# A change to a kernel

A Trainium2 kernel in raw Bass. Each change is traced through the code before it is run; then its result is given, and at the end why.

## The inputs

From the reference program:

~~~python
kernel_name = 'mk_hybrid_d1_jaxref_r4_fb9d23'
~~~

The reference program's inputs, by name, type and shape:

~~~text
L0_attn_a_u: float32 [2, 2048, 256]
L0_attn_a_A_diag: float32 [256]
L0_attn_a_Bmat: float32 [256, 256]
L0_attn_a_Cmat: float32 [256, 256]
L0_attn_a_Dmat: float32 [256, 256]
L0_attn_a_h0: float32 [256]
L0_attn_a_ln_gamma: float32 [256]
L0_attn_a_ln_beta: float32 [256]
L0_attn_b_w_kv_down: float32 [256, 128]
L0_attn_b_w_kv_up: float32 [128, 2048]
L0_attn_b_w_q: float32 [256, 1024]
L0_attn_b_w_out: float32 [1024, 256]
L0_ffn_W_r: float32 [256, 256]
L0_ffn_W_k: float32 [256, 256]
L0_ffn_W_v: float32 [256, 256]
L0_ffn_mu_r: float32 [256]
L0_ffn_mu_k: float32 [256]
~~~

## The kernel

This version passes the check below. Parts that the changes do not touch are left out, as marked.

~~~python
from contextlib import ExitStack
import concourse.bass as bass
from concourse import mybir
ALU = mybir.AluOpType
ACT = mybir.ActivationFunctionType
AX = mybir.AxisListType
F32 = mybir.dt.float32
F32R = mybir.dt.float32r
BF16 = mybir.dt.bfloat16
P = 128
NB, T, C = 2, 2048, 256
CH = C // P
BLK = 512
NBLK = T // BLK
TPB = BLK // P
NT = T // P
NBL = NB * NBLK
NH, DH = 16, 64
NPAIR = NH // 2
RANK = 128
EPS = 1e-5
CLAMP = 1e6
MASKED = -3.0e38
WQKV = 2 * P + P + P
WPC = WQKV + C
NPROB = 4
NQ = 4
NKS, NVS = 7, 6
LEAD = 20
NDEN, QUAD = 8, 32
MIX = [(1, 0), (1, 1), (0, 0), (0, 1)]
UNITS = [(b, p, j) for b in range(NB) for p in range(NPAIR) for j in range(NBLK)]
NU = len(UNITS)
STATS_BEFORE = {(0, 1, 0): 1, (1, 2, 0): 0}
class Waits:
    def __init__(self, engine):
        self.engine, self.seen = engine, {}
    def wait_ge(self, sem, value):
        if value > self.seen.get(sem.name, 0):
            self.seen[sem.name] = value
            self.engine.wait_ge(sem, value)
def terms(a, b):
    return [(a[0], b[0]), (a[0], b[1]), (a[1], b[0])]
class Plan:
    def __init__(self):
        self.tasks, self.bank = [], {}
        self.normal, self.stats, self.roots, self.acc = {}, {}, {}, {}
        self.n_normal = self.n_stats = self.n_roots = self.n_acc = self.step = self.turn = 0
        self.count = [0] * 8
        self.in_steps, self.done, self.chores = False, set(), []
# ... lines 51 to 56 left out
        self.freed = [None] * 8
        self.phases()
    def take(self, task, *groups):
        entries = []
        for g in groups:
            free = [self.freed[b] for b in g if self.freed[b]]
            self.count[g[0]] += 1
            mark = (g[0], self.count[g[0]])
            for b in g:
                self.freed[b] = mark
            entries.append((g, free, mark))
        self.bank[task] = entries
    def any_bank(self, n):
        out = [((self.turn + i) % 8,) for i in range(n)]
        self.turn += n
        return out
    def one_bank(self):
        if self.in_steps:
            return (7,)
        self.turn += 1
        return ((7, 0, 1, 2, 3)[self.turn % 5],)
    def add(self, *task):
        kind = task[0]
        self.tasks.append(task)
        self.normal[task] = self.n_normal
        self.kinds[kind] = self.kinds.get(kind, 0) + 1
        self.nth[task] = self.kinds[kind]
        if kind in ("ssm_normal", "turn_normal"):
            self.n_normal += TPB
        elif kind in ("ssm_front", "turn"):
            self.take(task, *self.any_bank(CH))
        elif kind in ("tail_norm", "att_normal"):
            self.n_normal += 2
        elif kind in ("ssm_states", "ssm_output", "update"):
            self.take(task, *self.any_bank(2))
        elif kind == "products":
            self.take(task, *self.any_bank(4))
        elif kind in ("x_stats", "g_stats"):
            self.stats[task] = self.n_stats
            self.n_stats += 1
        elif kind == "inverse_std":
            self.n_roots += 1
            self.roots[task] = self.n_roots
        elif kind in ("query", "key", "value", "turn_max", "latent", "denominators", "turn_tiles", "project"):
            self.take(task, self.one_bank())
        elif kind == "maximum":
            self.take(task, (5, 6))
        elif kind == "score":
            n = 2 * (self.step_of[task[1:]] % 2)
            if task[2] >= TPB * UNITS[task[1]][2]:
                self.masked[task[1:]] = len(self.masked) + 1
            self.take(task, (n,), (n + 1,))
        elif kind == "accumulate":
            _, idx, t = task
            x0 = P * max(0, t - TPB * UNITS[idx][2])
            if t:
                self.n_acc += 2 if t == 1 and x0 else 1
            self.acc[idx, t] = self.n_acc
    def seq_stats(self, b, parts):
        out = []
        for i in range(parts):
            piece = [("x_stats", "seq", b, k) for k in range(b * NT + i * NT // parts, b * NT + (i + 1) * NT // parts)]
            if i == parts - 1:
                piece.append(("inverse_std", "seq", b, b * NT, (b + 1) * NT))
            out.append(piece)
        return out
    def add_all(self, tasks):
        for task in tasks:
            self.add(*task)
    def phases(self):
        self.first_layers()
        self.attention()
        self.freed = [None] * 8
        self.channel("b", self.mixer_stats(1, 3, 2))
    def mixer_stats(self, b, version, parts):
        return [[(*t, version) for t in piece] for piece in self.seq_stats(b, parts)]
    def first_layers(self):
        def stats(*blocks):
            for k in range(blocks[0] * TPB, (blocks[-1] + 1) * TPB):
                self.add("x_stats", "ssm", 0, k, 0)
            self.add("inverse_std", "ssm", blocks[0], blocks[0] * TPB, (blocks[-1] + 1) * TPB, 0)
        stats(0)
        self.add("ssm_normal", 0)
        self.add("ssm_front", 0)
        self.add("ssm_setup")
        stats(*range(1, NBLK))
        self.add("ssm_normal", 1)
        self.add("ssm_front", 1)
        self.add("mixer_weights", "a")
        for k in range(NBL + 4):
            tail, mixed, updated = k - 1, k - 2, k - 3
            if k < NBL:
                self.add("ssm_states", k)
            if 0 <= mixed < NBL:
                self.add("turn_normal", "a", mixed)
            if 0 <= updated < NBL:
                self.add("update", "a", updated)
            if 0 <= mixed < NBL:
                self.add("turn", "a", mixed)
                self.add("mix_tokens", "a", mixed)
            if 0 <= tail < NBL:
                self.add("tail_norm", tail * TPB)
                self.add("tail_norm", tail * TPB + 2)
            if k == 0:
                stats(*range(NBLK, NBL))
            if k + 2 < NBL:
                self.add("ssm_normal", k + 2)
            if k < NBL:
                self.add("ssm_output", k)
            if k + 2 < NBL:
                self.add("ssm_front", k + 2)
            if 0 <= tail < NBL:
                self.add("tail_add", tail * TPB)
                self.add("tail_add", tail * TPB + 2)
            if 0 <= mixed < NBL:
                self.add("products", "a", mixed)
                self.add("square", "a", mixed)
            for n in range(tail * TPB, (tail + 1) * TPB):
                if 0 <= tail < NBL:
                    self.add("x_stats", "seq", tail // NBLK, n, 1)
            for n in range(k * TPB, (k + 1) * TPB):
                if k < NBL:
                    self.add("g_stats", n)
            if k <= NBL:
                self.add("inverse_std", "round", k, max(0, tail) * TPB, min(k + 1, NBL) * TPB, 0)
            if 0 <= k - 4 < NBLK:
                for n in range((k - 4) * TPB, (k - 3) * TPB):
                    self.add("x_stats", "seq", 0, n, 2)
            if k - 4 == NBLK - 1:
                self.add("inverse_std", "seq", 0, 0, NT, 2)
    def channel(self, w, between):
        between = between + [[]] * (NBL + 1 - len(between))
        self.add("channel_start", w)
        self.add("mixer_weights", w)
        for i in range(2):
            self.add("turn_normal", w, i)
            self.add("turn", w, i)
        self.add("turn_normal", w, 2)
        for i in range(NBL + 1):
            if i == 0:
                self.add("mix_tokens", w, 0)
            if i + 1 < NBL:
                self.add("mix_tokens", w, i + 1)
            if i < NBL:
                self.add("products", w, i)
                self.add("square", w, i)
            for piece in between[i]:
                self.add_all(piece if isinstance(piece, list) else [piece])
            if i + 2 < NBL:
                self.add("turn", w, i + 2)
            if i + 3 < NBL:
                self.add("turn_normal", w, i + 3)
            if i:
                self.add("update", w, i - 1)
    def need(self, *task):
        if task in self.done:
            return
        self.done.add(task)
        kind = task[0]
        if kind == "turn_tiles":
            _, b, t = task
            if b:
                self.need("query", self.unit_of(b - 1, NPAIR - 1, t // TPB))
            self.need("att_normal", b, t)
        elif kind == "latent":
            _, b, j = task
            if b:
                self.need("key", self.unit_of(b - 1, NPAIR - 1, j))
                self.need("value", self.unit_of(b - 1, NPAIR - 1, j))
            for t in range(j * TPB, (j + 1) * TPB, 2):
                self.need("turn_tiles", b, t)
        elif kind in ("query", "key", "value"):
            b, p, j = UNITS[task[1]]
            self.need("latent", b, j)
            self.need("load_pair", b * NPAIR + p)
            while chores := [x for x in self.chores if x[0] == "pair_lo"]:
                self.chore(chores[0])
            if kind == "query" and task[1] >= NQ:
                assert ("score", task[1] - NQ, TPB * (UNITS[task[1] - NQ][2] + 1) - 1) in self.done
        elif kind == "maximum":
            _, idx, c, t = task
            self.need("query", idx)
            self.need("key", idx - UNITS[idx][2] + c)
        elif kind == "load_pair" and task[1] >= 2:
            assert all((k, (task[1] - 1) * NBLK - 1) in self.done for k in ("query", "key", "value"))
        elif kind == "load_out" and task[1] >= 2:
            assert ("project", (task[1] - 1) * NBLK - 1, 1) in self.done
        elif kind == "project":
            assert ("load_out", UNITS[task[1]][0] * NPAIR + UNITS[task[1]][1]) in self.done
        elif kind == "minus_max" and task[1]:
            self.need("turn_max", task[1] - 1)
        elif kind == "turn_max":
            idx = task[1]
            assert ("minus_max", idx) in self.done
        elif kind == "score":
            self.need("turn_max", task[1])
        elif kind == "take_out" and task[1] >= 2:
            assert ("two_parts", task[1] - 2) in self.done
        elif kind == "two_parts" and task[1]:
            assert ("project", task[1] - 1, 1) in self.done
        elif kind == "weigh":
            _, idx, t = task
            self.need("value", idx - UNITS[idx][2] + t // TPB)
        self.add(*task)
        if kind == "turn_tiles" and task[2] + 2 < NT:
            self.need("att_normal", task[1], task[2] + 2)
        if kind == "load_pair":
            self.chores += [("pair_lo", task[1], i) for i in range(2)]
    def chore(self, task):
        self.chores.remove(task)
        self.need(*task)
    @staticmethod
    def unit_of(b, p, j):
        return (b * NPAIR + p) * NBLK + j
# ... lines 271 to 282 left out
        return sorted(out, key=lambda x: x[:2])
    def attention(self):
        self.freed = [None] * 8
# ... lines 286 to 288 left out
        for kind in ("key", "query", "value"):
            self.need(kind, 0)
        steps = list(self.step_of)
        maxima = [(idx, c, t) for idx, (_, _, j) in enumerate(UNITS) for c in range(j + 1) for t in range(TPB)]
        fillers, side, at, s = self.fillers(), [], 0, -2
        later = []
        loads = [(start_of - LEAD - 14, ("load_pair", n)) for n, start_of in enumerate(self.start[::NBLK])]
        loads += [(start_of - 10, ("load_out", n)) for n, start_of in enumerate(self.start[::NBLK])]
        def maximum():
            nonlocal at
            idx, c, t = maxima[at]
            self.need("maximum", idx, c, t)
            at += 1
            if (c, t) == (UNITS[idx][2], TPB - 1):
                self.need("minus_max", idx)
                fillers.append((s + 2, self.start[idx] - 4, ("turn_max", idx)))
            chore()
        def chore():
            if self.chores:
                self.chore(self.chores[0])
        def filler(latest):
            open_ = sorted((x for x in fillers if x[0] <= s and x[2] not in self.done), key=lambda x: x[1])
            if open_ and open_[0][1] <= latest:
                fillers.remove(open_[0])
                self.need(*open_[0][2])
        def output(idx):
            later.extend([(s + 2, ("denominators", idx)), (s + 6, ("invert", idx)), (s + 8, ("scale_out", idx)), (s + 10, ("two_parts", idx))])
        def due(kind):
            ready = [x for x in later if x[1][0] == kind and x[0] <= s]
            if not ready or kind == "two_parts" and ready[0][1][1] and ("project", ready[0][1][1] - 1, 1) not in self.done:
                return False
            later.remove(ready[0])
            self.need(*ready[0][1])
            if kind == "two_parts":
                fillers.extend([(s + 2, s + 4 + half, ("project", ready[0][1][1], half)) for half in range(2)])
            return True
# ... lines 325 to 362 left out
            due("two_parts")
            due("scale_out")
            if not due("denominators"):
                filler(s + 8)
            if side:
                self.add_all(side.pop(0))
        self.in_steps = False
        while fillers or later:
            s += 2
            for kind in ("invert", "two_parts", "scale_out", "denominators"):
                due(kind)
            for _ in range(2):
                filler(10 ** 6)
            fillers = [x for x in fillers if x[2] not in self.done]
        assert at == len(maxima) and not side
def build(nc, u, wA, wF, wKD, wPair, aDiag, h0, gb, mu, out):
    plan = Plan()
    rden_rows = nc.dram_tensor("rden_rows", (2, BLK), F32).ap()
    tasks, step_of = plan.tasks, plan.step_of
    with ExitStack() as ctx:
        def sb(where, name, shape, dt=F32):
            return where.enter_context(nc.sbuf_tensor(name, shape, dt))
        def sem(name):
            return ctx.enter_context(nc.semaphore(name))
        scores = ctx.enter_context(nc.psum_tensor("scores", [P, 4, BLK], F32))
        heads_out = ctx.enter_context(nc.psum_tensor("heads_out", [P, BLK], F32))
        two_heads = ctx.enter_context(nc.psum_tensor("two_heads", [P, 2, BLK], F32))
        beside = ctx.enter_context(nc.psum_tensor("beside", [P, BLK], F32))
# ... lines 391 to 393 left out
        def bank(task, i=0):
            return banks[plan.bank[task][i][0][0]]
        def free(task, i=0):
            return [(emptied[b], n) for b, n in plan.bank[task][i][1]]
        def full(task, i=0):
            b, n = plan.bank[task][i][2]
            return filled[b], n
        def empty(task, i=0):
            b, n = plan.bank[task][i][2]
            return emptied[b], n
# ... lines 404 to 408 left out
        bn_stats, bn_aggr, normalised, var_eps, root, rstd_ok = (
            sem(s) for s in ("bn_stats", "bn_aggr", "normalised", "var_eps", "root", "rstd_ok"))
# ... lines 411 to 415 left out
        ffn = {w: {s: sem(f"{s}_{w}") for s in ("edge", "mix_old", "mix", "relu", "kact", "x_plus_ffn")}
               for w in "ab"}
        kd_hi_ok, kd_ok, wP_hi_ok, wP_ok, wO_hi_ok, wO_ok = (
            sem(s) for s in ("kd_hi_ok", "kd_ok", "wP_hi_ok", "wP_ok", "wO_hi_ok", "wO_ok"))
        att_xT_hi_ok, lat_hi_ok, q_hi_ok, k_hi_ok = (sem(s) for s in ("att_xT_hi_ok", "lat_hi_ok", "q_hi_ok", "k_hi_ok"))
        row_max_ok, weighed, acc_ok, oT_raw_ok, oT_ok, oT_hi_ok, oT_lo_ok = (
            sem(s) for s in ("row_max_ok", "weighed", "acc_ok", "oT_raw_ok", "oT_ok", "oT_hi_ok", "oT_lo_ok"))
        den_spread, inverted, rden_out, rden_in = (sem(s) for s in ("den_spread", "inverted", "rden_out", "rden_in"))
        X = sb(ctx, "X", [P, NB * NT, C])
# ... lines 425 to 429 left out
        minus_mean = sb(ctx, "minus_mean", [P, NB * NT])
        def channel_weights(where, w):
            return {"w": sb(where, f"wF{w}", [P, 3, CH, C]), "mu": sb(where, f"mu{w}", [P, 2, CH]),
                    "one_mu": sb(where, f"one_mu{w}", [P, 2, CH])}
        def channel_memory(where, w):
            return {"xn": sb(where, f"xnF{w}", [P, 2, TPB, C]), "xT": sb(where, f"xTF{w}", [P, 2, CH, BLK + 1]),
                    "mix": sb(where, f"mix{w}", [P, 2, 2, CH, BLK]), "relu": sb(where, f"relu{w}", [P, CH, BLK]),
                    "kact": sb(where, f"kact{w}", [P, 2, CH, BLK]),
                    "gate": sb(where, f"gate{w}", [P, 2, TPB, C]), "upd": sb(where, f"upd{w}", [P, 2, TPB, C])}
        M = {}
        with ExitStack() as tail_scope:
            gamma_beta = sb(tail_scope, "gamma_beta", [P, 2, C])
            G = sb(tail_scope, "G", [P, NB * NT, C])
            nrm = sb(tail_scope, "nrm", [P, 2, 2, C])
            clp = sb(tail_scope, "clp", [P, 2, 2, C])
# ... lines 445 to 458 left out
            M["a"] = channel_memory(tail_scope, "a")
        with ExitStack() as ph:
            axT_hi = sb(ph, "att_xT_hi", [P, CH, T], F32R)
            axT_lo = sb(ph, "att_xT_lo", [P, CH, T], F32R)
            lat_hi = sb(ph, "lat_hi", [P, T], F32R)
            lat_lo = sb(ph, "lat_lo", [P, T], F32R)
            kd_hi = sb(ph, "kd_hi", [P, CH, RANK], F32R)
            kd_lo = sb(ph, "kd_lo", [P, CH, RANK], F32R)
            wP_raw = sb(ph, "wP_raw", [P, WPC])
            wP_hi = [sb(ph, f"wP_hi{i}", [P, WPC], F32R) for i in range(2)]
            wP_lo = [sb(ph, f"wP_lo{i}", [P, WPC], F32R) for i in range(2)]
            q_hi = [sb(ph, f"q_hi{i}", [P, BLK], F32R) for i in range(NQ)]
            q_lo = [sb(ph, f"q_lo{i}", [P, BLK], F32R) for i in range(NQ)]
            neg_max = [sb(ph, f"neg_max{i}", [P, BLK], F32R) for i in range(NQ)]
            k_hi = [sb(ph, f"k_hi{i}", [P, BLK], F32R) for i in range(NKS)]
            k_lo = [sb(ph, f"k_lo{i}", [P, BLK], F32R) for i in range(NKS)]
            V = [sb(ph, f"V{i}", [P, TPB, P]) for i in range(NVS)]
            prob = [sb(ph, f"prob{i}", [P, 2, BLK]) for i in range(NPROB)]
            kd_raw = prob[NPROB - 1][:, 0, 0:CH * RANK].rearrange("p (c r) -> p c r", c=CH)
            axn = [sb(ph, f"att_xn{i}", [P, C]) for i in range(4)]
            acc = [sb(ph, f"acc{i}", [P, 2, BLK]) for i in range(2)]
            ones = sb(ph, "ones", [P, QUAD])
            sel = sb(ph, "sel", [P, P], F32R)
            mask = sb(ph, "mask", [P, BLK])
            limit = sb(ph, "limit", [P, P])
            part_max = sb(ph, "part_max", [P, TPB, 2, NBLK])
            row_max = sb(ph, "row_max", [P, TPB, 2, DH])
            den_rows = sb(ph, "den_rows", [P, BLK // 2])
            den = sb(ph, "den", [2 * NDEN, BLK // NDEN])
            inverse = sb(ph, "inverse", [2 * NDEN, BLK // NDEN])
            rden = sb(ph, "rden", [P, BLK])
            oT = [sb(ph, f"oT{i}", [P, BLK]) for i in range(2)]
            oT_hi = sb(ph, "oT_hi", [P, BLK], F32R)
# ... lines 492 to 495 left out
        def wp(n, a, z):
            return wP_hi[n % 2][:, a:z], wP_lo[n % 2][:, a:z]
        def unit(idx):
            b, p, j = UNITS[idx]
            return b, b * NPAIR + p, j
        def head(h):
            return slice(h * DH, (h + 1) * DH)
        def last_step(idx):
            return idx, TPB * (UNITS[idx][2] + 1) - 1
        def last_of_pair(idx):
            return last_step(idx // NBLK * NBLK + NBLK - 1)
        def seq_roots(b, version):
            return plan.roots["inverse_std", "seq", b, b * NT, (b + 1) * NT, version]
        def ssm_roots(i):
            a, z = (0, 1) if i == 0 else (1, NBLK) if i < NBLK else (NBLK, NBL)
            return plan.roots["inverse_std", "ssm", a, a * TPB, z * TPB, 0]
        def round_roots(k):
            return plan.roots["inverse_std", "round", k, max(0, k - 1) * TPB, min(k + 1, NBL) * TPB, 0]
        def turn_roots(f, i):
            return round_roots(i + 1) if f == "a" else seq_roots(i // NBLK, 3)
        att_end = ("project", NU - 1, 1)
        def tensor_program(pe):
            w = Waits(pe)
            def product(dst, pairs, first=True, last=True):
                for n, (l, r) in enumerate(pairs):
                    made = pe.matmul(dst, l, r, start=first and n == 0, stop=last and n == len(pairs) - 1)
                return made
            def transposed(task, normal, xn_of):
                for h in range(CH):
                    for s, v in free(task, h):
                        w.wait_ge(s, v)
                    for t in range(TPB):
                        w.wait_ge(normalised, plan.normal[normal] + t + 1)
                        w.wait_ge(ident_ok, 1)
                        made = pe.transpose(bank(task, h)[:, t * P:(t + 1) * P], xn_of(t)[:, h * P:(h + 1) * P], ident[:, :])
                    made.then_inc(full(task, h)[0], 1)
            for task in tasks:
# ... lines 533 to 553 left out
                        for q in range(2):
                            cols = slice((t + q) * P, (t + q + 1) * P)
                            pairs = [(xT[:, x, c, cols], wA_sb[:, 2, c, :]) for c in range(CH)]
                            pairs += [(xs[:, s_, c, cols], wA_sb[:, 1, c, :]) for c in range(CH)]
                            made = product(bank(task, t // 2)[:, q * C:(q + 1) * C], pairs)
                        made.then_inc(full(task, t // 2)[0], 1)
                elif kind == "channel_start":
                    w.wait_ge(*empty(att_end))
                elif kind == "turn":
                    _, f, i = task
                    transposed(task, ("turn_normal", f, i), lambda t: M[f]["xn"][:, i % 2, t, :])
                elif kind == "products":
                    _, f, i = task
                    wt, mix = wgt[f]["w"], M[f]["mix"][:, i % 2]
                    w.wait_ge(wF_in, 16 if f == "a" else 32)
                    w.wait_ge(ffn[f]["mix"], 4 * i + 2)
                    for m in range(CH):
                        for s, v in free(task, m):
                            w.wait_ge(s, v)
                        pairs = [(wt[:, 1, c, m * P:(m + 1) * P], mix[:, 1, c, :]) for c in range(CH)]
                        product(bank(task, m), pairs).then_inc(full(task, m)[0], 1)
                    w.wait_ge(ffn[f]["mix"], 4 * i + 4)
                    for t0 in range(0, TPB, 2):
                        k = CH + t0 // 2
# ... lines 578 to 712 left out
                elif kind == "project":
# ... lines 714 to 717 left out
                    w.wait_ge(oT_lo_ok, idx + 1)
                    w.wait_ge(wO_ok, n + 1)
                    for q in range(2):
                        cs = slice((2 * half + q) * P, (2 * half + q + 1) * P)
                        made = product(bank(task)[:, q * C:(q + 1) * C], terms((oT_hi[:, cs], oT_lo[:, cs]), wp(n, 4 * P, 4 * P + C)))
                    made.then_inc(full(task)[0], 1)
        def vector_program(ve):
            w = Waits(ve)
            def split(hi, lo, raw, hi_sem, lo_sem, n):
                ve.tensor_copy(hi, raw).then_inc(hi_sem, 1)
                w.wait_ge(hi_sem, n)
                ve.tensor_tensor(lo, raw, hi, ALU.subtract).then_inc(lo_sem, 1)
            def tile_stats(task, k, src):
                n = plan.stats[task]
                w.wait_ge(bn_aggr, n - 3)
                w.wait_ge(minus_mean_ok, n_roots)
                if task[-1] == 3:
                    w.wait_ge(normalised, plan.normal[task])
                ve.bn_stats(stats[:, n % 4, :], src).then_inc(bn_stats, 1)
                w.wait_ge(bn_stats, n + 1)
                ve.bn_aggr(mean_var[:, k, :], stats[:, n % 4, :]).then_inc(bn_aggr, 1)
            n_stats = n_roots = 0
            for task in tasks:
                kind = task[0]
                if kind == "x_stats":
# ... lines 743 to 747 left out
                    elif version == 2:
                        w.wait_ge(ffn["a"]["x_plus_ffn"], k // 2 + 1)
                    else:
                        w.wait_ge(*empty(("project", plan.unit_of(b, NPAIR - 1, k % NT // TPB), 1)))
                    tile_stats(task, k, X[:, k, :])
                    n_stats += 1
# ... lines 754 to 758 left out
                elif kind == "inverse_std":
                    a, z, n = task[3], task[4], plan.roots[task]
                    w.wait_ge(bn_aggr, n_stats)
                    ve.tensor_scalar(std[:, a:z], mean_var[:, a:z, 1], EPS, None, ALU.add).then_inc(var_eps, 1)
                    w.wait_ge(root, n)
                    ve.reciprocal(rstd[:, a:z], std[:, a:z]).then_inc(rstd_ok, 1)
                    w.wait_ge(rstd_ok, n)
                    w.wait_ge(normalised, plan.normal[task])
                    ve.scalar_tensor_tensor(out=minus_mean[:, a:z], in0=mean_var[:, a:z, 0], scalar=-1.0, in1=rstd[:, a:z],
                                            op0=ALU.mult, op1=ALU.mult).then_inc(minus_mean_ok, 1)
                    n_roots = n
                elif kind == "ssm_setup":
                    ve.memset(zeros[:, :], 0.0).then_inc(zeros_ok, 1)
                    w.wait_ge(small_in, 48)
                    ve.tensor_scalar(a_abs[:, :], a_in[:, :], -1.0, None, ALU.mult).then_inc(soft_v, 1)
                    w.wait_ge(soft_v, 1)
                    ve.tensor_tensor(a_abs[:, :], a_abs[:, :], a_in[:, :], ALU.min).then_inc(soft_v, 1)
# ... lines 776 to 780 left out
                    for h in range(CH):
                        ve.tensor_scalar(decay[:, h, :], zeros[:, :], a_col[:, h:h + 1], None, ALU.subtract).then_inc(decay_ok, 1)
                elif kind == "ssm_states":
                    i = task[1]
# ... lines 785 to 794 left out
                elif kind == "tail_add":
# ... lines 796 to 800 left out
                    ve.tensor_scalar(clp[:, s_, :, :], nrm[:, s_, :, :], -CLAMP, CLAMP, ALU.max, ALU.min)
                    ve.tensor_tensor(msk[:, s_, :, :], nrm[:, s_, :, :], nrm[:, s_, :, :], ALU.is_equal).then_inc(not_nan, 1)
                    ve.tensor_scalar(fin[:, s_, :, :], nrm[:, s_, :, :], 0.0, 0.0, ALU.mult, ALU.is_equal)
                    w.wait_ge(not_nan, m + 1)
                    ve.tensor_tensor(clp[:, s_, :, :], clp[:, s_, :, :], msk[:, s_, :, :], ALU.mult).then_inc(no_nan, 1)
                    w.wait_ge(no_nan, m + 1)
                    ve.copy_predicated(clp[:, s_, :, :], fin[:, s_, :, :], nrm[:, s_, :, :]).then_inc(nan_to_num, 1)
                elif kind == "mixer_weights":
                    f = task[1]
                    n = 1 if f == "a" else 2
                    w.wait_ge(mu_in, 16 * n)
                    ve.tensor_scalar(wgt[f]["one_mu"][:, :, :], wgt[f]["mu"][:, :, :], -1.0, 1.0, ALU.mult, ALU.add).then_inc(mu_ok, 1)
                elif kind == "channel_start":
                    w.wait_ge(*empty(att_end))
                elif kind == "turn":
                    _, f, i = task
                    b, j = divmod(i, NBLK)
                    s_, xT, done = i % 2, M[f]["xT"], ffn[f]
                    w.wait_ge(done["mix"], 4 * (i - 1))
                    w.wait_ge(done["mix_old"], 4 * (i - 1))
                    if j == 0:
                        ve.memset(xT[:, s_, :, 0:1], 0.0).then_inc(done["edge"], 1)
                    else:
                        w.wait_ge(*empty(("turn", f, i - 1), 1))
                        ve.tensor_copy(xT[:, s_, :, 0:1], xT[:, 1 - s_, :, BLK:BLK + 1]).then_inc(done["edge"], 1)
                elif kind == "mix_tokens":
                    _, f, i = task
                    s_, xT, mix, done = i % 2, M[f]["xT"], M[f]["mix"], ffn[f]
                    for n, (r, h) in enumerate(MIX):
                        w.wait_ge(done["mix_old"], 4 * i + n + 1)
                        ve.scalar_tensor_tensor(out=mix[:, s_, r, h, :], in0=xT[:, s_, h, 1:BLK + 1], scalar=wgt[f]["mu"][:, r, h:h + 1],
                                                in1=mix[:, s_, r, h, :], op0=ALU.mult, op1=ALU.add).then_inc(done["mix"], 1)
                elif kind == "update":
                    _, f, i = task
                    s_, m_, done = i % 2, M[f], ffn[f]
                    for t0 in range(0, TPB, 2):
                        w.wait_ge(*full(task, t0 // 2))
                        w.wait_ge(*empty(("products", f, i), CH + t0 // 2))
                        w.wait_ge(done["x_plus_ffn"], 2 * (i - 1))
                        ve.tensor_tensor(m_["upd"][:, s_, t0:t0 + 2, :], bank(task, t0 // 2).rearrange("p (t c) -> p t c", c=C),
                                         m_["gate"][:, s_, t0:t0 + 2, :], ALU.mult).then_inc(empty(task, t0 // 2)[0], 1)
                elif kind == "attention_start":
                    w.wait_ge(ffn["a"]["x_plus_ffn"], 2 * NBL)
                elif kind == "latent_weights":
                    w.wait_ge(kd_in, 16)
                    split(kd_hi[:, :, :], kd_lo[:, :, :], kd_raw[:, :, :], kd_hi_ok, kd_ok, 1)
                elif kind == "pair_lo":
                    _, n, i = task
                    cols = slice(i * 2 * P, (i + 1) * 2 * P)
                    w.wait_ge(wP_hi_ok, n + 1)
                    ve.tensor_tensor(wP_lo[n % 2][:, cols], wP_raw[:, cols], wP_hi[n % 2][:, cols], ALU.subtract).then_inc(wP_ok, 1)
                elif kind == "load_out":
                    n = task[1]
                    w.wait_ge(wO_hi_ok, n + 1)
                    ve.tensor_tensor(wP_lo[n % 2][:, WQKV:], wP_raw[:, WQKV:], wP_hi[n % 2][:, WQKV:], ALU.subtract).then_inc(wO_ok, 1)
                elif kind == "turn_tiles":
                    _, b, t = task
# ... lines 858 to 919 left out
        def scalar_program(ac):
            w = Waits(ac)
            def normalise(dst, src, k):
                return ac.activation(dst, src, ACT.Identity, bias=minus_mean[:, k:k + 1], scale=rstd[:, k:k + 1])
            for task in tasks:
# ... lines 925 to 954 left out
                elif kind == "tail_norm":
                    k = task[1]
                    m = k // 2
                    w.wait_ge(minus_mean_ok, round_roots(k // TPB))
                    w.wait_ge(nan_to_num, m - 1)
                    for q in range(2):
                        normalise(nrm[:, m % 2, q, :], G[:, k + q, :], k + q).then_inc(normalised, 1)
                elif kind == "channel_start":
                    w.wait_ge(*empty(att_end))
                elif kind == "turn_normal":
                    _, f, i = task
                    w.wait_ge(minus_mean_ok, turn_roots(f, i))
                    if i >= 2:
                        w.wait_ge(*full(("turn", f, i - 2), 1))
                    for t in range(TPB):
                        normalise(M[f]["xn"][:, i % 2, t, :], X[:, i * TPB + t, :], i * TPB + t).then_inc(normalised, 1)
                elif kind == "turn":
                    _, f, i = task
                    for h in range(CH):
                        w.wait_ge(*full(task, h))
                        w.wait_ge(ffn[f]["mix"], 4 * (i - 1))
                        w.wait_ge(ffn[f]["mix_old"], 4 * (i - 1))
                        ac.activation(M[f]["xT"][:, i % 2, h, 1:BLK + 1], bank(task, h), ACT.Copy).then_inc(empty(task, h)[0], 1)
                elif kind == "mix_tokens":
                    _, f, i = task
                    w.wait_ge(mu_ok, 1 if f == "a" else 2)
                    if i >= 2:
                        w.wait_ge(*full(("products", f, i - 2), 3))
# ... lines 983 to 1098 left out
        def gpsimd_program(po):
# ... lines 1100 to 1104 left out
            for task in tasks:
                kind = task[0]
                if kind == "tail_norm":
                    k = task[1]
                    m = k // 2
                    two = nrm[:, m % 2, :, :]
                    w.wait_ge(normalised, plan.normal[task] + 2)
                    w.wait_ge(small_in, 48)
                    po.tensor_tensor(two, two, gamma_beta[:, 0:1, :].broadcast_to([P, 2, C]), ALU.mult).then_inc(act_gamma, 1)
                    w.wait_ge(act_gamma, m + 1)
                    po.tensor_tensor(two, two, gamma_beta[:, 1:2, :].broadcast_to([P, 2, C]), ALU.add).then_inc(act_beta, 1)
                elif kind == "tail_add":
                    k = task[1]
                    m = k // 2
                    w.wait_ge(nan_to_num, m + 1)
                    po.tensor_tensor(X[:, k:k + 2, :], X[:, k:k + 2, :], clp[:, m % 2, :, :], ALU.add).then_inc(x_plus_ssm, 1)
                elif kind == "channel_start":
                    w.wait_ge(*empty(att_end))
                elif kind == "update":
                    _, f, i = task
                    for t0 in range(0, TPB, 2):
                        k = i * TPB + t0
                        w.wait_ge(*empty(task, t0 // 2))
                        po.tensor_tensor(X[:, k:k + 2, :], X[:, k:k + 2, :], M[f]["upd"][:, i % 2, t0:t0 + 2, :], ALU.add).then_inc(ffn[f]["x_plus_ffn"], 1)
                elif kind == "attention_start":
                    w.wait_ge(ffn["a"]["x_plus_ffn"], 2 * NBL)
                    po.memset(mask[:, :], 0.0).then_inc(att_fill, 1)
                    w.wait_ge(att_fill, 1)
                    po.affine_select(out=mask[:, :], in_=mask[:, :], compare_op=ALU.is_ge, fill=MASKED, base=BLK - P,
                                     pattern=[[-1, BLK]], channel_multiplier=1).then_inc(att_const, 1)
                    po.memset(limit[:, :], -MASKED).then_inc(att_fill, 1)
                    w.wait_ge(att_fill, 2)
                    po.affine_select(out=limit[:, :], in_=limit[:, :], compare_op=ALU.is_ge, fill=MASKED, base=0,
                                     pattern=[[1, P]], channel_multiplier=-1).then_inc(att_const, 1)
                    po.memset(ones[:, :], 1.0).then_inc(att_fill, 1)
                    po.memset(sel[:, :].bitcast(F32), 0.0).then_inc(att_fill, 1)
                    po.memset(row_max[:, :, 0, :], 0.0).then_inc(att_fill, 1)
                    po.memset(row_max[:, :, 1, :], 0.0).then_inc(att_fill, 1)
                    w.wait_ge(att_fill, 6)
                    for h in range(2):
# ... lines 1145 to 1173 left out
        def sync_program(sp):
            w = Waits(sp)
            def load_x(i):
                sp.dma_start(X[:, i * TPB:(i + 1) * TPB, :],
                             u[i * BLK:(i + 1) * BLK, :].rearrange("(t p) c -> p t c", p=P)).then_inc(x_in[i], 16)
# ... lines 1179 to 1188 left out
            for task in tasks:
# ... lines 1190 to 1199 left out
                elif kind == "invert":
# ... lines 1201 to 1206 left out
                    for h in range(2):
                        sp.dma_start(rden[head(h), :], rden_rows[h:h + 1, :].broadcast_to([DH, BLK])).then_inc(rden_in, 16)
                elif kind == "load_pair" and task[1]:
                    n = task[1]
                    w.wait_ge(wP_ok, 2 * n)
                    w.wait_ge(wO_ok, n)
                    sp.dma_start(wP_raw[:, :], wPair[n % NPAIR]).then_inc(wP_in, 16)
                elif kind == "channel_start" and task[1] == "b":
                    w.wait_ge(*empty(att_end))
                    sp.dma_start(wgt["b"]["mu"][:, :, :], mu).then_inc(mu_in, 16)
                    sp.dma_start(wgt["b"]["w"][:, :, :, :], wF).then_inc(wF_in, 16)
                elif kind == "update" and task[1] == "b":
                    i = task[2]
                    w.wait_ge(ffn["b"]["x_plus_ffn"], 2 * i + 2)
                    sp.dma_start(out[i * BLK:(i + 1) * BLK, :].rearrange("(t p) c -> p t c", p=P),
                                 X[:, i * TPB:(i + 1) * TPB, :]).then_inc(stored, 16)
# ... lines 1223 to 1228 left out
def kernel(L0_attn_a_u, L0_attn_a_A_diag, L0_attn_a_Bmat, L0_attn_a_Cmat, L0_attn_a_Dmat, L0_attn_a_h0,
# ... lines 1230 to 1234 left out
    def halves(w):
        return np.asarray(w).reshape(CH, P, -1).transpose(1, 0, 2)
    def cols(v):
        return np.asarray(v).reshape(CH, P).T
    wq, up, wo = np.asarray(L0_attn_b_w_q), np.asarray(L0_attn_b_w_kv_up), np.asarray(L0_attn_b_w_out)
    HD = NH * DH
# ... lines 1241 to 1255 left out
    args = [nc.dram_tensor(k, v.shape, mybir.dt.from_np(v.dtype), kind="ExternalInput").ap() for k, v in arrays.items()]
    out = nc.dram_tensor("out", (NB * T, C), F32, kind="ExternalOutput").ap()
# ... lines 1258 to 1261 left out
~~~

## The check

Each version is built for the chip and then run in the instruction-level simulator with its race detector on. The run must end, and the outputs must be finite and agree with the reference within bounds. A version can fail by a data race, a semaphore race, a deadlock, NaN or inf, wrong values, a read of memory that it has not written, or a refusal by the build. The simulator fills memory that was never written with NaN and refuses most reads of bytes that still belong to an earlier tile.

## Change 1, to the kernel above

~~~diff
--- before.py
+++ after.py
@@ -126,8 +126,6 @@
     def phases(self):
         self.first_layers()
         self.attention()
-        self.freed = [None] * 8
-        self.channel("b", self.mixer_stats(1, 3, 2))
     def mixer_stats(self, b, version, parts):
         return [[(*t, version) for t in piece] for piece in self.seq_stats(b, parts)]
     def first_layers(self):
@@ -184,30 +182,24 @@
                     self.add("x_stats", "seq", 0, n, 2)
             if k - 4 == NBLK - 1:
                 self.add("inverse_std", "seq", 0, 0, NT, 2)
-    def channel(self, w, between):
-        between = between + [[]] * (NBL + 1 - len(between))
-        self.add("channel_start", w)
-        self.add("mixer_weights", w)
-        for i in range(2):
-            self.add("turn_normal", w, i)
-            self.add("turn", w, i)
-        self.add("turn_normal", w, 2)
+    def last_mixer(self):
+        yield [("mixer_start",), ("turn", "b", 0), ("turn", "b", 1), ("turn_normal", "b", 2), ("mix_tokens", "b", 0)]
         for i in range(NBL + 1):
-            if i == 0:
-                self.add("mix_tokens", w, 0)
+            piece = []
             if i + 1 < NBL:
-                self.add("mix_tokens", w, i + 1)
+                piece.append(("mix_tokens", "b", i + 1))
             if i < NBL:
-                self.add("products", w, i)
-                self.add("square", w, i)
-            for piece in between[i]:
-                self.add_all(piece if isinstance(piece, list) else [piece])
+                piece += [("products", "b", i), ("square", "b", i)]
+            for a, z in [(NBLK, NBL - 1)] if i == 0 else [(NBL - 1, NBL)] if i == 3 else []:
+                piece += [("x_stats", "seq", 1, k, 3) for k in range(a * TPB, z * TPB)]
+                piece.append(("inverse_std", "seq", 1, a * TPB, z * TPB, 3))
             if i + 2 < NBL:
-                self.add("turn", w, i + 2)
+                piece.append(("turn", "b", i + 2))
             if i + 3 < NBL:
-                self.add("turn_normal", w, i + 3)
+                piece.append(("turn_normal", "b", i + 3))
             if i:
-                self.add("update", w, i - 1)
+                piece.append(("update", "b", i - 1))
+            yield piece
     def need(self, *task):
         if task in self.done:
             return
@@ -366,15 +358,19 @@
                 filler(s + 8)
             if side:
                 self.add_all(side.pop(0))
+            if s == len(steps) - 2:
+                self.add_all([("channel_start", "b"), ("mixer_weights", "b"), ("turn_normal", "b", 0), ("turn_normal", "b", 1)])
         self.in_steps = False
-        while fillers or later:
-            s += 2
-            for kind in ("invert", "two_parts", "scale_out", "denominators"):
-                due(kind)
-            for _ in range(2):
+        for n, piece in enumerate(self.last_mixer()):
+            self.add_all(piece)
+            s += 4
+            for kind in ("invert", "scale_out", "two_parts", "denominators") if n else ():
+                if due(kind) and kind == "invert":
+                    break
+            for _ in range(4):
                 filler(10 ** 6)
             fillers = [x for x in fillers if x[2] not in self.done]
-        assert at == len(maxima) and not side
+        assert at == len(maxima) and not side and not later and not fillers
 def build(nc, u, wA, wF, wKD, wPair, aDiag, h0, gb, mu, out):
     plan = Plan()
     rden_rows = nc.dram_tensor("rden_rows", (2, BLK), F32).ap()
@@ -435,7 +431,7 @@
             return {"xn": sb(where, f"xnF{w}", [P, 2, TPB, C]), "xT": sb(where, f"xTF{w}", [P, 2, CH, BLK + 1]),
                     "mix": sb(where, f"mix{w}", [P, 2, 2, CH, BLK]), "relu": sb(where, f"relu{w}", [P, CH, BLK]),
                     "kact": sb(where, f"kact{w}", [P, 2, CH, BLK]),
-                    "gate": sb(where, f"gate{w}", [P, 2, TPB, C]), "upd": sb(where, f"upd{w}", [P, 2, TPB, C])}
+                    "gate": sb(where, f"gate{w}", [P, 2, TPB, C])}
         M = {}
         with ExitStack() as tail_scope:
             gamma_beta = sb(tail_scope, "gamma_beta", [P, 2, C])
@@ -462,9 +458,13 @@
             axT_lo = sb(ph, "att_xT_lo", [P, CH, T], F32R)
             lat_hi = sb(ph, "lat_hi", [P, T], F32R)
             lat_lo = sb(ph, "lat_lo", [P, T], F32R)
+            axn = [sb(ph, f"att_xn{i}", [P, C]) for i in range(4)]
+            mask = sb(ph, "mask", [P, BLK])
+            part_max = sb(ph, "part_max", [P, TPB, 2, NBLK])
+            row_max = sb(ph, "row_max", [P, TPB, 2, DH])
+            wP_raw = sb(ph, "wP_raw", [P, WPC])
             kd_hi = sb(ph, "kd_hi", [P, CH, RANK], F32R)
             kd_lo = sb(ph, "kd_lo", [P, CH, RANK], F32R)
-            wP_raw = sb(ph, "wP_raw", [P, WPC])
             wP_hi = [sb(ph, f"wP_hi{i}", [P, WPC], F32R) for i in range(2)]
             wP_lo = [sb(ph, f"wP_lo{i}", [P, WPC], F32R) for i in range(2)]
             q_hi = [sb(ph, f"q_hi{i}", [P, BLK], F32R) for i in range(NQ)]
@@ -475,14 +475,10 @@
             V = [sb(ph, f"V{i}", [P, TPB, P]) for i in range(NVS)]
             prob = [sb(ph, f"prob{i}", [P, 2, BLK]) for i in range(NPROB)]
             kd_raw = prob[NPROB - 1][:, 0, 0:CH * RANK].rearrange("p (c r) -> p c r", c=CH)
-            axn = [sb(ph, f"att_xn{i}", [P, C]) for i in range(4)]
             acc = [sb(ph, f"acc{i}", [P, 2, BLK]) for i in range(2)]
             ones = sb(ph, "ones", [P, QUAD])
             sel = sb(ph, "sel", [P, P], F32R)
-            mask = sb(ph, "mask", [P, BLK])
             limit = sb(ph, "limit", [P, P])
-            part_max = sb(ph, "part_max", [P, TPB, 2, NBLK])
-            row_max = sb(ph, "row_max", [P, TPB, 2, DH])
             den_rows = sb(ph, "den_rows", [P, BLK // 2])
             den = sb(ph, "den", [2 * NDEN, BLK // NDEN])
             inverse = sb(ph, "inverse", [2 * NDEN, BLK // NDEN])
@@ -512,8 +508,18 @@
         def round_roots(k):
             return plan.roots["inverse_std", "round", k, max(0, k - 1) * TPB, min(k + 1, NBL) * TPB, 0]
         def turn_roots(f, i):
-            return round_roots(i + 1) if f == "a" else seq_roots(i // NBLK, 3)
-        att_end = ("project", NU - 1, 1)
+            if f == "a":
+                return round_roots(i + 1)
+            if i < NBLK:
+                return seq_roots(0, 3)
+            a, z = (NBLK, NBL - 1) if i < NBL - 1 else (NBL - 1, NBL)
+            return plan.roots["inverse_std", "seq", 1, a * TPB, z * TPB, 3]
+        def attention_read(b):
+            return plan.normal["att_normal", b, NT - 2] + 2
+        def attention_memory(w):
+            for kind in ("query", "key", "value", "turn_max"):
+                w.wait_ge(*full((kind, NU - 1)))
+            w.wait_ge(wO_ok, NB * NPAIR)
         def tensor_program(pe):
             w = Waits(pe)
             def product(dst, pairs, first=True, last=True):
@@ -557,8 +563,8 @@
                             pairs += [(xs[:, s_, c, cols], wA_sb[:, 1, c, :]) for c in range(CH)]
                             made = product(bank(task, t // 2)[:, q * C:(q + 1) * C], pairs)
                         made.then_inc(full(task, t // 2)[0], 1)
-                elif kind == "channel_start":
-                    w.wait_ge(*empty(att_end))
+                elif kind == "mixer_start":
+                    w.wait_ge(oT_raw_ok, NU)
                 elif kind == "turn":
                     _, f, i = task
                     transposed(task, ("turn_normal", f, i), lambda t: M[f]["xn"][:, i % 2, t, :])
@@ -731,8 +737,8 @@
                 n = plan.stats[task]
                 w.wait_ge(bn_aggr, n - 3)
                 w.wait_ge(minus_mean_ok, n_roots)
-                if task[-1] == 3:
-                    w.wait_ge(normalised, plan.normal[task])
+                if task[0] == "x_stats" and task[-1] == 3:
+                    w.wait_ge(normalised, attention_read(task[2]))
                 ve.bn_stats(stats[:, n % 4, :], src).then_inc(bn_stats, 1)
                 w.wait_ge(bn_stats, n + 1)
                 ve.bn_aggr(mean_var[:, k, :], stats[:, n % 4, :]).then_inc(bn_aggr, 1)
@@ -763,7 +769,7 @@
                     w.wait_ge(root, n)
                     ve.reciprocal(rstd[:, a:z], std[:, a:z]).then_inc(rstd_ok, 1)
                     w.wait_ge(rstd_ok, n)
-                    w.wait_ge(normalised, plan.normal[task])
+                    w.wait_ge(normalised, attention_read(task[2]) if task[-1] == 3 else plan.normal[task])
                     ve.scalar_tensor_tensor(out=minus_mean[:, a:z], in0=mean_var[:, a:z, 0], scalar=-1.0, in1=rstd[:, a:z],
                                             op0=ALU.mult, op1=ALU.mult).then_inc(minus_mean_ok, 1)
                     n_roots = n
@@ -811,7 +817,7 @@
                     w.wait_ge(mu_in, 16 * n)
                     ve.tensor_scalar(wgt[f]["one_mu"][:, :, :], wgt[f]["mu"][:, :, :], -1.0, 1.0, ALU.mult, ALU.add).then_inc(mu_ok, 1)
                 elif kind == "channel_start":
-                    w.wait_ge(*empty(att_end))
+                    attention_memory(w)
                 elif kind == "turn":
                     _, f, i = task
                     b, j = divmod(i, NBLK)
@@ -836,8 +842,7 @@
                     for t0 in range(0, TPB, 2):
                         w.wait_ge(*full(task, t0 // 2))
                         w.wait_ge(*empty(("products", f, i), CH + t0 // 2))
-                        w.wait_ge(done["x_plus_ffn"], 2 * (i - 1))
-                        ve.tensor_tensor(m_["upd"][:, s_, t0:t0 + 2, :], bank(task, t0 // 2).rearrange("p (t c) -> p t c", c=C),
+                        ve.tensor_tensor(m_["gate"][:, s_, t0:t0 + 2, :], bank(task, t0 // 2).rearrange("p (t c) -> p t c", c=C),
                                          m_["gate"][:, s_, t0:t0 + 2, :], ALU.mult).then_inc(empty(task, t0 // 2)[0], 1)
                 elif kind == "attention_start":
                     w.wait_ge(ffn["a"]["x_plus_ffn"], 2 * NBL)
@@ -960,7 +965,7 @@
                     for q in range(2):
                         normalise(nrm[:, m % 2, q, :], G[:, k + q, :], k + q).then_inc(normalised, 1)
                 elif kind == "channel_start":
-                    w.wait_ge(*empty(att_end))
+                    attention_memory(w)
                 elif kind == "turn_normal":
                     _, f, i = task
                     w.wait_ge(minus_mean_ok, turn_roots(f, i))
@@ -1118,14 +1123,12 @@
                     m = k // 2
                     w.wait_ge(nan_to_num, m + 1)
                     po.tensor_tensor(X[:, k:k + 2, :], X[:, k:k + 2, :], clp[:, m % 2, :, :], ALU.add).then_inc(x_plus_ssm, 1)
-                elif kind == "channel_start":
-                    w.wait_ge(*empty(att_end))
                 elif kind == "update":
                     _, f, i = task
                     for t0 in range(0, TPB, 2):
                         k = i * TPB + t0
                         w.wait_ge(*empty(task, t0 // 2))
-                        po.tensor_tensor(X[:, k:k + 2, :], X[:, k:k + 2, :], M[f]["upd"][:, i % 2, t0:t0 + 2, :], ALU.add).then_inc(ffn[f]["x_plus_ffn"], 1)
+                        po.tensor_tensor(X[:, k:k + 2, :], X[:, k:k + 2, :], M[f]["gate"][:, i % 2, t0:t0 + 2, :], ALU.add).then_inc(ffn[f]["x_plus_ffn"], 1)
                 elif kind == "attention_start":
                     w.wait_ge(ffn["a"]["x_plus_ffn"], 2 * NBL)
                     po.memset(mask[:, :], 0.0).then_inc(att_fill, 1)
@@ -1211,8 +1214,8 @@
                     w.wait_ge(wP_ok, 2 * n)
                     w.wait_ge(wO_ok, n)
                     sp.dma_start(wP_raw[:, :], wPair[n % NPAIR]).then_inc(wP_in, 16)
-                elif kind == "channel_start" and task[1] == "b":
-                    w.wait_ge(*empty(att_end))
+                elif kind == "channel_start":
+                    attention_memory(w)
                     sp.dma_start(wgt["b"]["mu"][:, :, :], mu).then_inc(mu_in, 16)
                     sp.dma_start(wgt["b"]["w"][:, :, :, :], wF).then_inc(wF_in, 16)
                 elif kind == "update" and task[1] == "b":
~~~

### Trace

1. The diff, in order.
- `phases`: the reset of `freed` and the separate `channel("b", ...)` go.
- `last_mixer` yields mixer b as pieces, with batch 1 statistics split into blocks 4-6 and 7.
- `attention`: `channel_start`, `mixer_weights` and two `turn_normal` are added at `s == len(steps) - 2`. The drain loop runs one piece per trip, `s += 4`.
- `upd` goes from `channel_memory`; the update product is written over `gate`.
- `axn`, `mask`, `part_max`, `row_max` move towards the start of `ph`, and `wP_raw` moves ahead of `kd_hi`.
- `turn_roots`, `attention_read`, `attention_memory` are changed or new.
- The tensor engine waits for `oT_raw_ok >= NU`; vector, scalar and sync call `attention_memory`; gpsimd loses its wait.
- `x_stats` and `inverse_std` version 3 wait for `attention_read`.

2. Does the new b memory overlay something still live? In bytes per partition: weights 6144 + 16 + 16, xn 8192, xT 8208, mix 16384, relu 4096, kact 8192, gate 8192, in all 59440. The `ph` order gives axT 32768, lat 16384 (49152), axn 4096 (53248), mask 2048 (55296), part_max 128 (55424), row_max 2048 (57472), wP_raw 3072 (60544). If the unseen lines place b at the base of `ph`, b ends inside `wP_raw`, about 1,100 bytes before `kd_hi`. With `upd` the total would be 67632, reaching into `wP_hi`, which the last `project` reads. The placement line is left out; the sizes fit that reading closely.

3. Are the readers of those buffers finished? The last query, key and value products read axT/lat and wP; `full(...)` fires on their completion. `turn_max` of unit 127 follows `minus_max`, hence all maxima, hence part_max, row_max and the likely reader of `mask`. `limit`, with keys on partitions, belongs to the score steps and is left beyond b. `wO_ok >= NB * NPAIR` = 16 follows the last subtraction from `wP_raw`, and that subtraction waited for `wO_hi_ok`. The last two `pair_lo` reads of `wP_raw` precede it in the vector queue, and the query, key and value products use their outputs. Scalar writes xn, vector writes one_mu and the edge, sync writes mu and w, and each has called `attention_memory`. The printed gpsimd update writes only X. This closes for the readers in view.

4. Root indices. Blocks 0-3 use `seq_roots(0, 3)`, whose task is presumably in the unseen side list. Blocks 4, 5, 6 use the root over tiles 16:28, added in piece i=0; `turn_normal` b 4 comes in piece i=1, later. Block 7 uses tiles 28:32, added in piece i=3; its `turn_normal` is in piece i=4. Each root is issued before its consumer on both engines.

5. `attention_read(b)` is the count after the last `att_normal` of batch b. Can overwriting statistics hit a pending mixer normalise? `turn_normal` b 0, 1, 2 read tiles 0-11, while the new roots write 16:28 and 28:32. Block 4 is normalised only after the new root. The scalar `root` also lies after earlier normalises in a strict FIFO queue. Disjoint columns close it. The old `task[-1] == 3` also caught `("g_stats", 3)`, whose `task[2]` would be out of range; the new test on `x_stats` excludes it.

6. Does vector wait for `empty(project 127, 1)` before that project is in the plan? Let E be the last `s` of the step loop and take `output(127)` at s0 = E-2. `denominators` is then due at E, inside the loop. Trip n=1 has s=E+8: `invert`, break. Trip n=2, s=E+12: `scale_out`, `two_parts`, projects ready at E+14. Trip n=3, s=E+16: both projects by `filler`. Piece i=3 is n=4 and holds the block 7 statistics, after them. The order works.

7. What if s0 = E? Then `invert`, due at E+6, would be taken at n=1 ahead of `denominators`, since the tuple lists it first and breaks: a bad order. The lines that call `output` and set the loop's range are partly left out. The empty tuple at n=0 and the break suit a step loop that has already drained `denominators`. This remains open, without evidence for failure.

8. PSUM. `freed` is no longer reset, so the first `turn` and `products` tasks of mixer b get the marks of the last users of scores, maximum and bank 7, and wait for their `emptied` counts. For the pair (5, 6) both entries hold bank 5's mark, so a later single user of 6 waits on `emptied[5]`, correctly. `weigh` takes no entry; bank 4 (`heads_out`) would be unguarded, and `oT_raw_ok >= NU` covers it before the first turn. Later `denominators` and `project` use `one_bank` with tracked marks. The increments of each `emptied[b]` are serialised by the next taker's wait.

9. `gate` in place. Vector waits for `full(update)` and for the gate half, `empty(products, CH + t0//2)`, then multiplies elementwise on identical addresses. A full element-for-element overlap is not the shifted overlap that breaks. The operands are one PSUM and one SBUF input, within the Trainium skill's limit in its PSUM page of one PSUM tensor input for VectorE. Gpsimd waits for `empty(task, t0//2)` and reads SBUF only.

10. Who overwrites `gate[i % 2]` next? The writer for products i+2. For i=0, slot 0 is rewritten at products 2 while gpsimd reads it in update 0. The removed vector wait `x_plus_ffn >= 2*(i-1)` protected `upd`; now the gate writer itself needs the gpsimd read to be over. If it waits for `x_plus_ffn`, safe; if only for `empty(update, i-2)`, the gpsimd read would race. That writer lies in the omitted scalar lines. Nothing printed shows the weaker wait, so this is a risk and not a finding.

11. X itself. `x_stats` version 3 waits for the last project's emptying of each block; normalise follows those statistics, and update b follows through turn, products and the gate. Sync stores after `x_plus_ffn >= 2*i + 2`. Closed by the same chain as the earlier phase, with block 7 covered in step 6.

12. Weighing. No printed line yields a certain fault. The risks are the gate rewrite (a race) first, then the `invert` order (a deadlock). The riskiest new access is mixer b memory over attention memory, closed by `attention_memory` and the extent of about 59440 bytes. The forecast is a pass, with reserve for the unseen gate wait.

Verdict before the run: it passes the check (chance of passing: 66 in 100).

### Result

The version deadlocked.

~~~text
DeadlockException: Deadlock detected!
simulate(): machine quiescent with 8 timeline(s) still parked — deadlock:
  Core 0: DVE waits for SP, SP waits for DVE.
  Core 0: DVE is stuck at I-22172 (EventSemaphore, just before kernel.py:916): den_spread (Sem183) is 1008 and must be >= 1024. SP I-692 (DMACopy, kernel.py:1202) would add 16, but comes 6 instructions after I-683, where SP is stuck.
  Core 0: SP is stuck at I-683 (EventSemaphore, just before kernel.py:1207): inverted (Sem184) is 63 and must be >= 64. DVE I-22173 (Reciprocal, kernel.py:916) would add 1, but comes 1 instruction after I-22172, where DVE is stuck.
  Core 0: PL is stuck at I-3494 (TensorTensor, kernel.py:1131): emptied4 (Sem112) is 16 and must be >= 17. DVE I-22187 (TensorTensor, kernel.py:845) would add 1, but comes 9 instructions after I-22172, where DVE is stuck; 6 more instructions would add to it.
  Core 0: PE is stuck at I-17370 (EventSemaphore, just before kernel.py:527): mix_b (Sem162) is 8 and must be >= 10. DVE I-22175 (TensorScalarPtr, kernel.py:837) would add 1, but comes 2 instructions after I-22172, where DVE is stuck; 23 more instructions would add to it.
  Core 0: ACT is stuck at I-27883 (Activation, kernel.py:1103): oT_ok (Sem180) is 63 and must be >= 64. PL I-3499 (TensorTensor, kernel.py:1172) would add 1, but comes 3 instructions after I-3494, where PL is stuck.
~~~

## Trying a fix

Step 7 holds: DVE needs den_spread 1024 and SP needs inverted 64, both 16 or 1 times NU = 64, so unit 63's invert precedes its denominators in the plan. A repair must put denominators first; doing so in the drain tuple holds whichever step calls output.

~~~diff
--- before.py
+++ after.py
@@ -365,5 +365,5 @@
             self.add_all(piece)
             s += 4
-            for kind in ("invert", "scale_out", "two_parts", "denominators") if n else ():
+            for kind in ("denominators", "invert", "scale_out", "two_parts") if n else ():
                 if due(kind) and kind == "invert":
                     break
~~~

Trip n = 1 now plans denominators and then invert, and breaks; scale_out and two_parts follow at n = 2, the projects at n = 3, before the block 7 statistics at n = 4. Every wait in the reported cycle then points to earlier work. No memory is added, and bank marks follow the new order. The left-out wait of the gate writer remains the main risk, since the deadlock may have hidden a race there. Chance of passing: 82 in 100.

The patched version passed the check.

The run confirms that serving `denominators` before `invert` ends the deadlock; the patched version was not run on a chip. The patch cures the fault and gives up no printed overlap or part of the change. The forecast's trip numbers assume `output(63)` at E, a guess at left-out lines. No race showed at the gate. Serving `denominators` at trip 0 would be another place, untried.

## Why change 1 failed

Every queue follows the one plan in order. With `invert` planned first, SP waits for `inverted` 64 ahead of its own DMA that would bring `den_spread` to 1024, and the DVE reciprocal that would raise `inverted` waits for that DMA. The offsets in `output` ask for `denominators` first, but the serving tuple decides the order when both tasks are due in one trip. The old loop also listed `denominators` last, but its `s += 2` served it at E+2, before `invert` at E+6. Two in-order queues wait on each other, so a chip would hang too: the Trainium skill's page "Debugging Trainium Hangs" names unsatisfiable semaphore waits as a cause.

The trace in hindsight. Step 7 reached the fault and dropped it: "a bad order", then "remains open, without evidence for failure". It took the empty tuple at n=0 and the `break` as signs that `denominators` was already drained. Step 6 had assumed `output(127)` at E-2 without a check.

The `output` call is not printed, but the last score step is `len(steps) - 1`, so the last unit's output can hardly be ready before the trip with `s == len(steps) - 2`.

Steps 3 and 6 also misname the last unit: `NU` is 2 × 8 × 4 = 64, so it is 63, not 127. With `output(63)` at E, step 6's trips still hold for `scale_out`, `two_parts` and the projects, also in the patched version.

Step 2 is also wrong in a detail: on its own layout, 67632 bytes would end inside `wP_hi[1]`, short of the columns from 67712 on that the last `project`, of pair 15, reads.

The gate rewrite that step 10 left open stands unchanged in the patched version, where the race detector reported nothing.

To carry over. When a scheduling loop's stride or first serving trip changes, list which chained tasks become due together and check that the serving order leaves no queue waiting, directly or through another queue, for work that stands later in its own order. Do this for the latest possible start, not only the convenient one.
